# A change to a kernel

A Trainium2 kernel in Tile for eight cores. Each change is traced through the code before it is run; then its result is given, and at the end why.

## The inputs

From the reference program:

~~~python
kernel_name = 'mk_prb_d1_jaxref_r8_2837e1'
~~~

The reference program's inputs, by name, type and shape, before any split over the cores:

~~~text
L0_attn_hidden_states: bfloat16 [8, 512, 128]
L0_attn_Wq: bfloat16 [128, 128]
L0_attn_bq: bfloat16 [128]
L0_attn_Wk: bfloat16 [128, 128]
L0_attn_bk: bfloat16 [128]
L0_attn_Wv: bfloat16 [128, 128]
L0_attn_bv: bfloat16 [128]
L0_attn_Wo: bfloat16 [128, 128]
L0_attn_bo: bfloat16 [128]
L0_attn_Wpk: bfloat16 [128, 128]
L0_attn_bpk: bfloat16 [128]
L0_attn_Wpq: bfloat16 [128, 128]
L0_attn_bpq: bfloat16 [128]
L0_attn_rel_emb: bfloat16 [64, 128]
L0_attn_ln_g: bfloat16 [128]
L0_attn_ln_b: bfloat16 [128]
L0_ffn_router_w: bfloat16 [8, 128]
L0_ffn_w1_w: bfloat16 [8, 512, 128]
L0_ffn_w1_b: bfloat16 [8, 512]
L0_ffn_w2_w: bfloat16 [8, 128, 512]
L0_ffn_w2_b: bfloat16 [8, 128]
L0_ffn_wg_w: bfloat16 [8, 512, 128]
L0_ffn_wg_b: bfloat16 [8, 512]
~~~

## The kernel

This version passes the check below. Parts that the changes do not touch are left out, as marked.

~~~python
import ml_dtypes
import numpy as np
import concourse.bass as bass
from concourse import mybir
BF = mybir.dt.bfloat16
F32 = mybir.dt.float32
ACTF = mybir.ActivationFunctionType
ALU = mybir.AluOpType
AX = mybir.AxisListType
NH, HD, S, H = 16, 8, 512, 128
E, F = 8, 512
SCALE = float(1.0 / np.sqrt(np.float32(24.0)))
# ... lines 13 to 22 left out
UZ = 383
UY = 191
WZ = 368
WY = 176
GROUPS = [(0, 0), (0, 1), (1, 0), (1, 1)]
def make_consts():
# ... lines 29 to 31 left out
    parts["ident"] = np.eye(128)
    oh1 = np.zeros((128, UZ))
    for u in range(UZ):
        oh1[bucket(191 - u), u] = 1
    oh2 = np.zeros((128, UY))
    for u in range(UY):
        oh2[bucket(u - 95), u] = 1
    parts["oh1"] = oh1
    parts["oh2"] = oh2
    perm = np.zeros((128, 128))
    for i in range(128):
        perm[(i % 16) * 8 + i // 16, i] = 1
    parts["perm"] = perm
    n1 = 256 + UZ + UY
    for t in range(2):
        for rot in range(2):
# ... lines 48 to 51 left out
            for i in range(128):
                if h[i] // 8 == t:
                    base = ((h[i] % 8) * 16 + 32 * rot) % 128
# ... lines 55 to 58 left out
            parts["sel%d%d" % (t, rot)] = sel
            parts["r8%d%d" % (t, rot)] = r8
            parts["m63%d%d" % (t, rot)] = m63
            parts["m0%d%d" % (t, rot)] = m0
# ... lines 63 to 69 left out
        if r < 8:
            mm[i] = 1
        elif 9 <= r <= 11:
            s = r - 9
            mm[i] = (k // 32 == s)
            ind[i] = (x >= 32 * s + 96)
        elif 12 <= r <= 14:
            s = r - 11
            mm[i] = (k // 32 == s)
            ind[i] = (x < 32 * s - 64)
    parts["mmid"] = mm
    parts["ind"] = ind
    sz = np.zeros((128, 128))
    for j in range(4):
        sz[32 * j + 8, 32 * j: 32 * j + 32] = 1
    parts["selz"] = sz
    for gi, (t, par) in enumerate(GROUPS):
        so = np.zeros((128, 128))
        for j in range(4):
            for dd in range(8):
                so[8 * (8 * t + par + 2 * j) + dd, 32 * j + dd] = 1
        parts["selo%d" % gi] = so
    parts["dmask"] = (15 - p[:, None] // 8 == np.arange(16)[None, :]).astype(np.float64)
    off = {}
    cur = 0
    cols = []
    for n, a in parts.items():
        off[n] = (cur, a.shape[1])
        cur += a.shape[1]
        cols.append(a)
    cb = np.concatenate(cols, 1).astype(ml_dtypes.bfloat16)
    cf = np.zeros((128, 3), np.float32)
    for par in range(2):
        cf[:, par] = ((p // 16) % 2 == par)
    cf[:, 2] = (row == 8)
    return cb, off, cf, n1
def input_shard_spec():
    return {"L0_attn_hidden_states": (("core_a", "core_b", "hbm"), None, None)}
def ppos(c, q):
    if c == 0:
        return q + 64
    if c == 1:
        return q if q < 64 else (q + 704 if q < 320 else q + 256)
    if c == 2:
        return q + 1792 if q < 192 else (q + 1344 if q < 448 else q + 2048)
    return q + 1984
PIECES = [(0, 0, 512), (1, 0, 64), (1, 64, 320), (1, 320, 512), (2, 0, 192), (2, 192, 448), (2, 448, 512),
          (3, 0, 512)]
def kernel(tc, ins, outs):
    nc = tc.nc
    cbn, off, cfn, n1 = make_consts()
    cb_d = nc.inline_tensor(cbn, name="const_bf")
    cf_d = nc.inline_tensor(cfn, name="const_f32")
    g = {k.replace("L0_", ""): v for k, v in ins.items()}
    out = outs[0]
    with tc.sbuf_pool(name="sb", bufs=1) as sb, \
            tc.sbuf_pool(name="wk", bufs=3) as wk, \
            tc.sbuf_pool(name="pp", bufs=8) as pp, \
            tc.psum_pool(name="pu", bufs=3) as pu, \
            tc.psum_pool(name="pg", bufs=2) as pg, \
            tc.tile_pool(name="dr", bufs=1, space=bass.MemoryType.DRAM) as dr, \
            tc.manual_schedule():
        def T(shape, dt, name):
            return sb.tile(shape, dt, name=name, tag=name)
        def unit():
            return pu.tile([128, 2, 512], F32, name="unit", tag="unit")
        def bank(dt=F32, n=512):
            return pg.tile([128, n], dt, name="bank", tag="bank")
        rel = T([64, 128], BF, "rel")
        xt = T([128, 4, 128], BF, "xt")
        cb = T([128, cbn.shape[1]], BF, "cb")
        cf = T([128, 3], F32, "cf")
        lng = T([64, 128], BF, "lng")
        lnb = T([64, 128], BF, "lnb")
        W = {n: T([128, 128], BF, n) for n in ["Wq", "Wk", "Wpk", "Wpq", "Wv", "Wo"]}
        cols = T([128, 4], BF, "cols")
        rows = T([1, 3, 128], BF, "rows")
        rwn = T([8, 128], BF, "rwn")
        b2 = T([8, 128], BF, "b2")
        bn_ = T([32, 2, 128], BF, "bn")
# ... lines 150 to 167 stand in the diff
        nc.vector.memset(onesq[:], 1.0)
        epsc = T([128, 8], F32, "epsc")
        nc.vector.memset(epsc[:], -0.5)
        wT = {}
        def load_expert(e):
            for n in ("wg", "w1"):
                wT[n, e] = T([128, 1, 512], BF, "%sT%d" % (n, e))
                nc.sync.dma_start_transpose(wT[n, e][:], g["ffn_%s_w" % n][e])
            wT["w2", e] = T([128, 4, 128], BF, "w2T%d" % e)
            nc.sync.dma_start_transpose(wT["w2", e][:], g["ffn_w2_w"][e])
        def C(n, rows_=128):
            o, w = off[n]
            return cb[0:rows_, o:o + w]
        rst = T([64, 6], F32, "rst")
        rmv = T([64, 2], F32, "rmv")
        st = T([128, 4, 6], F32, "st")
        mv = T([128, 4, 2], F32, "mv")
        rve = T([64, 1], F32, "rve")
        ve = T([128, 4], F32, "ve")
        rrs = T([64, 1], F32, "rrs")
        rs = T([128, 4], F32, "rs")
        nc.vector.bn_stats(rst[:], rel[:])
        nc.vector.bn_aggr(rmv[:], rst[:])
        nc.vector.tensor_scalar(rve[:], rmv[:, 1:2], 1e-5, None, op0=ALU.add)
        nc.gpsimd.tensor_tensor(out=rrs[:], in0=rve[:], in1=epsc[0:64, 0:1], op=ALU.pow)
        for c in range(4):
            nc.vector.bn_stats(st[:, c, :], xt[:, c, :])
        for c in range(4):
# ... lines 196 to 205 stand in the diff
        nc.gpsimd.dma_start(out=rows[:, 2, :], in_=g["attn_bo"][None, :])
        V1 = T([128, 4, 16, 32], BF, "V1")
        nc.gpsimd.memset(V1[:], 1.0)
        NBK = 3
        BKs = [T([128, 32 * 32 + 16], BF, "BK%d" % i) for i in range(NBK)]
# ... lines 211 to 305 stand in the diff
        nc.tensor.matmul(pl[:, 32:40], lhsT=onesq[:], rhs=rwT, start=True, stop=True)
        lg = T([128, 5, 8], F32, "lg")
        nc.vector.tensor_copy(lg[:], pl[:, 0:40].rearrange("p (c e) -> p c e", c=5))
        mrs = T([128, 4], F32, "mrs")
        nc.vector.tensor_tensor(out=mrs[:], in0=mv[:, :, 0], in1=rs[:], op=ALU.mult)
        lg2 = T([128, 2, 4, 8], F32, "lg2")
        nc.vector.tensor_tensor(out=lg2[:, 0], in0=lg[:, 0:4, :], in1=rs[:, :, None].to_broadcast([128, 4, 8]),
# ... lines 313 to 352 stand in the diff
            for rot in range(2):
# ... lines 354 to 395 stand in the diff
            g1 = (32 * j + 32) % 128
            un = unit()
            def mm(o, c, v, rot, q0, q1, start):
                b = g1 if rot else g0
                nc.tensor.matmul(o, lhsT=KA[v, t, par][b:b + 32, 128 * c:128 * c + 128],
                                 rhs=QB[t, rot][b:b + 32, 64 + q0:64 + q1], start=start, stop=True,
                                 skip_group_check=True, tile_position=(b, 0))
            mm(un[:, 0, 0:320], 0, "low", 1, 192, 512, True)
            mm(un[:, 1, 192:512], 3, "up", 0, 0, 320, True)
            mm(un[:, 0, 320:512], 1, "low", 1, 320, 512, False)
            mm(un[:, 1, 0:192], 2, "up", 0, 0, 192, False)
            P = pp.tile([128, 2560], BF, name="P", tag="P")
            p = P[:]
            nc.scalar.activation(bass.AP(p.tensor, p.offset + 256, [list(p.ap[0]), [1536, 2], [1, 512]]), un[:],
                                 ACTF.Exp, scale=SCALE)
            return P
        def expand(gi, j, n):
            hh = 8 * GROUPS[gi][0] + GROUPS[gi][1] + 2 * j
            BQ = wk.tile([128, 16, 32], BF, name="BQ", tag="BQ")
            nc.vector.tensor_tensor(out=BQ[:], in0=BQc[:, hh, None, :].to_broadcast([128, 16, 32]),
                                    in1=C("dmask")[:, :, None].to_broadcast([128, 16, 32]), op=ALU.mult)
            BK = BKs[n % NBK]
            nc.gpsimd.tensor_tensor(out=BK[:, 0:1024].rearrange("p (a x) -> p a x", a=32)[:, :, 16:32],
                                    in0=BKc[:, hh, :, None].to_broadcast([128, 32, 16]),
                                    in1=C("dmask")[:, None, :].to_broadcast([128, 32, 16]), op=ALU.mult)
            return BQ, BK
        def mid(gi, j, BQ, BK, P):
            t, par = GROUPS[gi]
            g0 = 32 * j
            g1 = (32 * j + 32) % 128
            un = unit()
            def mm(o, c, v, rot, rhs, start):
                b = g1 if rot else g0
                nc.tensor.matmul(o, lhsT=KA[v, t, par][b:b + 32, 128 * c:128 * c + 128], rhs=rhs, start=start,
                                 stop=False, skip_group_check=True, tile_position=(b, 0))
            qa = QM[t, 0][g0:g0 + 32]
            qb = QM[t, 1][g1:g1 + 32]
            ba = QB[t, 0][g0:g0 + 32]
            bb = QB[t, 1][g1:g1 + 32]
            mm(un[:, 0, 0:64], 1, "up", 0, ba[:, 64:128], True)
            mm(un[:, 1, 448:512], 2, "low", 1, bb[:, 64 + 448:64 + 512], True)
            mm(un[:, 0, 64:128], 0, "mid0", 0, qa[:, 0, 64:128], False)
            mm(un[:, 1, 384:448], 3, "mid1", 1, qb[:, 3, 0:64], False)
            for c in range(3):
                mm(un[:, 0, 128 * c + 128:128 * c + 256], c + 1, "mid0", 0, qa[:, c + 1, :], False)
                mm(un[:, 1, 128 * c:128 * c + 128], c, "mid1", 1, qb[:, c, :], False)
            for o in range(-64, 192, 16):
                c0 = 1 if o < 0 else 0
                c1 = 3 if o >= 128 else 4
                b, col = (0, o + 64) if o < 64 else (1, o - 64)
                ov = un[:, b, :].rearrange("p (c x) -> p c x", c=4)[:, c0:c1, col:col + 16]
                a0 = 8 * c0 + o // 16
                n = c1 - c0
                rhs = BQ[:, :, a0:a0 + 8 * (n - 1) + 1:8].rearrange("p r c -> p c r")
                nc.tensor.matmul(ov, lhsT=Z[gi, j][:, 176 - o:176 - o + 128], rhs=rhs, start=False, stop=False,
                                 skip_group_check=True)
            for c in range(4):
                for i in range(2):
                    seq = []
                    for s in range(4):
                        lo = 32 * s - 64
                        lo = max(lo, 0) if c == 0 else lo
                        seq.append((s, 0, lo, 64))
                    for s in (3, 2, 1, 0):
                        hi = 32 * s + 96
                        hi = min(hi, 128) if c == 3 else hi
                        seq.append((s, 1, 64, hi))
                    for s, b, lo, hi in seq:
                        col = 128 * c + (lo + 64 if b == 0 else lo - 64)
                        y = lo - 32 * s - 16 * i + 80
                        a = 32 * (8 * c + 2 * s + i)
                        st_ = 16 if i == 0 else 0
                        nc.tensor.matmul(un[32 * s:32 * s + 32, b, col:col + hi - lo],
                                         lhsT=BK[:, a + st_:a + st_ + 32], rhs=ZZ[gi, j][:, y:y + hi - lo],
                                         start=False, stop=(i == 1), skip_group_check=True,
                                         tile_position=(0, 32 * s))
            p = P[:]
            nc.scalar.activation(bass.AP(p.tensor, p.offset, [list(p.ap[0]), [128, 2], [768, 4], [1, 128]]),
                                 un[:].rearrange("p b (c x) -> p b c x", c=4), ACTF.Exp, scale=SCALE)
        ctxT = {}
        def pv(gi, Ps):
            t, par = GROUPS[gi]
            pvb = bank()
            for c, q0, q1 in PIECES:
                for j in range(4):
                    h = 8 * t + par + 2 * j
                    a = ppos(c, q0)
                    nc.tensor.matmul(pvb[32 * j:32 * j + 32, q0:q1], lhsT=V1[:, c, h, :], rhs=Ps[j][:, a:a + q1 - q0],
                                     start=(c == 0), stop=(c == 3), skip_group_check=True, tile_position=(0, 32 * j))
            cz = wk.tile([128, 512], BF, name="cz", tag="cz")
            nc.vector.tensor_copy(cz[:], pvb[:])
            zb = bank()
            nc.tensor.matmul(zb[:], lhsT=C("selz"), rhs=cz[:], start=True, stop=True)
            rz = wk.tile([128, 512], F32, name="rz", tag="rz")
            nc.vector.reciprocal(rz[:], zb[:])
            ctxT[gi] = T([128, 4, 128], BF, "ctxT%d" % gi)
            nc.vector.tensor_tensor(out=ctxT[gi][:], in0=pvb[:].rearrange("p (x c) -> p c x", c=4),
                                    in1=rz[:].rearrange("p (x c) -> p c x", c=4), op=ALU.mult)
        acc = T([128, 4, 128], F32, "acc")
        def ffn_in(e, fc, hT):
            u = unit()
            nc.tensor.matmul(u[:, 0, :], lhsT=wT["wg", e][:, 0, 128 * fc:128 * fc + 128], rhs=xnT[:],
                             start=True, stop=True)
            nc.tensor.matmul(u[:, 1, :], lhsT=wT["w1", e][:, 0, 128 * fc:128 * fc + 128], rhs=xnT[:],
                             start=True, stop=True)
            y = wk.tile([128, 512], BF, name="y", tag="y")
            i = 4 * e + fc
# ... lines 503 to 509 stand in the diff
                for fc in range(4):
# ... lines 511 to 543 stand in the diff
            for fc in range(4):
# ... lines 545 to 621 stand in the diff
~~~

## The check

Each version is built for the chip and then run in the instruction-level simulator with its race detector on. The run must end, and the outputs must be finite and agree with the reference within bounds. A version can fail by a data race, a semaphore race, a deadlock, NaN or inf, wrong values, a read of memory that it has not written, or a refusal by the build. The simulator fills memory that was never written with NaN and refuses most reads of bytes that still belong to an earlier tile. Tile gives a tile its slot at its first write; tiles of one tag take their slots in the order in which the code first writes them, while other ready work may be reordered; a deadlock over slots is found when the kernel is built.

## Change 1, to the kernel above

~~~diff
--- before.py
+++ after.py
@@ -150,18 +150,15 @@
         nc.sync.dma_start(out=xt[:], in_=g["attn_hidden_states"][0].rearrange("(p c) d -> p c d", p=128))
         nc.scalar.dma_start(out=rel[:], in_=g["attn_rel_emb"][:, :])
         nc.sync.dma_start(out=cb[:, 0:n1], in_=cb_d[:, 0:n1])
+        nc.scalar.dma_start(out=W["Wk"][:], in_=g["attn_Wk"][:, :])
+        nc.gpsimd.dma_start(out=rwn[:], in_=g["ffn_router_w"][:, :])
+        nc.gpsimd.dma_start(out=bn_[:, 0, :], in_=g["ffn_wg_b"].rearrange("e (c p) -> (e c) p", p=128))
+        nc.gpsimd.dma_start(out=bn_[:, 1, :], in_=g["ffn_w1_b"].rearrange("e (c p) -> (e c) p", p=128))
+        nc.scalar.dma_start(out=W["Wq"][:], in_=g["attn_Wq"][:, :])
         nc.scalar.dma_start(out=lng[:], in_=g["attn_ln_g"][None, :].to_broadcast([64, 128]))
-        nc.sync.dma_start(out=W["Wk"][:], in_=g["attn_Wk"][:, :])
         nc.scalar.dma_start(out=lnb[:], in_=g["attn_ln_b"][None, :].to_broadcast([64, 128]))
-        nc.sync.dma_start(out=W["Wq"][:], in_=g["attn_Wq"][:, :])
         nc.scalar.dma_start(out=W["Wpk"][:], in_=g["attn_Wpk"][:, :])
         nc.scalar.dma_start(out=W["Wpq"][:], in_=g["attn_Wpq"][:, :])
-        nc.scalar.dma_start(out=cols[:, 0:1], in_=g["attn_bq"][:, None])
-        nc.scalar.dma_start(out=cols[:, 1:2], in_=g["attn_bk"][:, None])
-        nc.sync.dma_start(out=rows[:, 0, :], in_=g["attn_bpk"][None, :])
-        nc.sync.dma_start(out=rows[:, 1, :], in_=g["attn_bpq"][None, :])
-        nc.sync.dma_start(out=cb[:, n1:], in_=cb_d[:, n1:])
-        nc.sync.dma_start(out=cf[:], in_=cf_d[:, :])
         ones = T([1, 512], BF, "ones")
         nc.vector.memset(ones[:], 1.0)
         onesq = T([128, 128], BF, "onesq")
@@ -196,10 +193,12 @@
             nc.vector.bn_aggr(mv[:, c, :], st[:, c, :])
         nc.vector.tensor_scalar(ve[:], mv[:, :, 1], 1e-5, None, op0=ALU.add)
         nc.gpsimd.tensor_tensor(out=rs[:], in0=ve[:], in1=epsc[:, 0:4], op=ALU.pow)
-        nc.gpsimd.dma_start(out=rwn[:], in_=g["ffn_router_w"][:, :])
+        nc.gpsimd.dma_start(out=cols[:, 0:1], in_=g["attn_bq"][:, None])
+        nc.gpsimd.dma_start(out=cols[:, 1:2], in_=g["attn_bk"][:, None])
+        nc.gpsimd.dma_start(out=rows[:, 0, :], in_=g["attn_bpk"][None, :])
+        nc.gpsimd.dma_start(out=rows[:, 1, :], in_=g["attn_bpq"][None, :])
+        nc.gpsimd.dma_start(out=cf[:], in_=cf_d[:, :])
         nc.gpsimd.dma_start(out=W["Wv"][:], in_=g["attn_Wv"][:, :])
-        nc.gpsimd.dma_start(out=bn_[:, 0, :], in_=g["ffn_wg_b"].rearrange("e (c p) -> (e c) p", p=128))
-        nc.gpsimd.dma_start(out=bn_[:, 1, :], in_=g["ffn_w1_b"].rearrange("e (c p) -> (e c) p", p=128))
         nc.gpsimd.dma_start(out=b2[:], in_=g["ffn_w2_b"][:, :])
         nc.gpsimd.dma_start(out=W["Wo"][:], in_=g["attn_Wo"][:, :])
         nc.gpsimd.dma_start(out=cols[:, 2:3], in_=g["attn_bv"][:, None])
@@ -211,95 +210,46 @@
         for b in BKs:
             nc.gpsimd.memset(b[:], 0.0)
         load_expert(0)
+        nc.sync.dma_start(out=cb[:, n1:], in_=cb_d[:, n1:])
+        load_expert(1)
+        Wp = {}
+        for n in ("Wk", "Wq"):
+            Wp[n] = T([128, 128], BF, n + "p")
+            nc.scalar.copy(Wp[n][:].rearrange("c (d h) -> c h d", d=8), W[n][:].rearrange("c (h d) -> c h d", d=8))
         re0 = T([64, 128], F32, "re0")
         nc.vector.tensor_scalar(re0[:], rel[:], rmv[:, 0:1], rrs[:, 0:1], op0=ALU.subtract, op1=ALU.mult)
         nc.vector.tensor_tensor(out=re0[:], in0=re0[:], in1=lng[:], op=ALU.mult)
         reb = T([64, 128], BF, "reb")
         nc.vector.tensor_tensor(out=reb[:], in0=re0[:], in1=lnb[:], op=ALU.add)
-        pr = bank(BF, 1024)
-        nc.tensor.transpose(pr[:, 0:64], reb[:], C("ident", 64)[:, 0:64])
-        reT = T([128, 64], BF, "reT")
-        nc.scalar.copy(reT[:], pr[:, 0:64])
         xn = T([128, 4, 128], BF, "xn")
         for c in range(4):
             nc.vector.tensor_scalar(xn[:, c, :], xt[:, c, :], mv[:, c, 0:1], rs[:, c:c + 1],
                                     op0=ALU.subtract, op1=ALU.mult)
-        ppo = bank()
-        for i, n in enumerate(["Wpk", "Wpq"]):
-            o = ppo[0:64, 128 * i:128 * i + 128]
-            nc.tensor.matmul(o, lhsT=reT[:], rhs=W[n][:], start=True, stop=False)
-            nc.tensor.matmul(o, lhsT=ones[:, 0:64], rhs=rows[:, i, :], start=False, stop=True)
-        pos = T([64, 256], BF, "pos")
-        nc.scalar.copy(pos[:].rearrange("p (i d h) -> p i h d", i=2, d=8),
-                       ppo[0:64, 0:256].rearrange("p (i h d) -> p i h d", i=2, d=8))
+        pT2 = bank(BF, 1024)
+        for c in range(4):
+            nc.tensor.transpose(pT2[:, 128 * c:128 * c + 128], xt[:, c, :], C("ident"))
+        nc.tensor.transpose(pT2[:, 512:520], rwn[:], C("ident", 8)[:, 0:8])
+        nc.tensor.transpose(pT2[:, 520:552], bn_[:, 0, :], C("ident", 32)[:, 0:32])
+        nc.tensor.transpose(pT2[:, 552:584], bn_[:, 1, :], C("ident", 32)[:, 0:32])
         pT = bank(BF, 1024)
         for c in range(4):
             nc.tensor.transpose(pT[:, 128 * c:128 * c + 128], xn[:, c, :], C("ident"))
         xnT = T([128, 512], BF, "xnT")
         xnN = T([128, 512], BF, "xnN")
         xnP = xnN[:].rearrange("p (a r) -> p r a", r=16)
-        pe = unit()
-        nc.tensor.matmul(pe[:, 0, 0:UZ], lhsT=pos[:, 0:128], rhs=C("oh1", 64), start=True, stop=True)
-        nc.tensor.matmul(pe[:, 1, 0:UY], lhsT=pos[:, 128:256], rhs=C("oh2", 64), start=True, stop=True)
+        nc.vector.tensor_copy(xnT[:], pT[:, 0:512])
+        xTr = T([128, 584], BF, "xTr")
+        nc.scalar.copy(xTr[:], pT2[:, 0:584])
         nc.vector.tensor_copy(xnN[:].rearrange("q (p c) -> q p c", c=4),
                               pT[:, 0:512].rearrange("q (c p) -> q p c", c=4))
-        nc.vector.tensor_copy(xnT[:], pT[:, 0:512])
-        pE = T([128, UZ + UY], BF, "pE")
-        pkE = pE[:, 0:UZ]
-        pqE = pE[:, UZ:UZ + UY]
-        nc.scalar.copy(pkE, pe[:, 0, 0:UZ])
-        nc.vector.tensor_copy(pqE, pe[:, 1, 0:UY])
-        p_d = dr.tile([128, UZ + UY], BF, name="p_d", tag="p_d")
-        nc.sync.dma_start(out=p_d[:, :], in_=pE[:])
-        colf = T([128, 4], F32, "colf")
-        pcl = bank()
-        nc.tensor.matmul(pcl[:, 0:2], lhsT=C("perm"), rhs=cols[:, 0:2], start=True, stop=True)
-        nc.vector.tensor_copy(colf[:, 0:2], pcl[:, 0:2])
-        pcol = T([128, 2], F32, "pcol")
-        Wp = {}
-        for n in ("Wk", "Wq"):
-            Wp[n] = T([128, 128], BF, n + "p")
-            nc.gpsimd.tensor_copy(Wp[n][:].rearrange("c (d h) -> c h d", d=8),
-                                  W[n][:].rearrange("c (h d) -> c h d", d=8))
-        pqk = unit()
-        nc.tensor.matmul(pqk[:, 1, :], lhsT=Wp["Wk"][:], rhs=xnP, start=True, stop=True)
-        nc.tensor.matmul(pqk[:, 0, :], lhsT=Wp["Wq"][:], rhs=xnP, start=True, stop=True)
-        kp = T([128, 512], BF, "kp")
-        qp = T([128, 512], BF, "qp")
-        nc.scalar.activation(kp[:], pqk[:, 1, :], ACTF.Identity, bias=colf[:, 1:2])
-        nc.vector.tensor_scalar(qp[:], pqk[:, 0, :], colf[:, 0:1], None, op0=ALU.add)
-        q_d = dr.tile([16, 128, 32], BF, name="q_d", tag="q_d")
-        k_d = dr.tile([16, 128, 32], BF, name="k_d", tag="k_d")
-        nc.scalar.dma_start(out=bass.AP(k_d[:, :, :].tensor, 15 * 4096, [[32, 128], [-4096, 16], [1, 32]]), in_=kp[:].rearrange("p (r a) -> p r a", r=16))
-        nc.scalar.dma_start(out=bass.AP(q_d[:, :, :].tensor, 15 * 4096, [[32, 128], [-4096, 16], [1, 32]]), in_=qp[:].rearrange("p (r a) -> p r a", r=16))
-        nc.vector.tensor_copy(pcol[:, 0:1], pqE[:, UY - 1:UY])
-        nc.vector.tensor_copy(pcol[:, 1:2], pqE[:, 0:1])
-        BQc = T([128, 16, 32], BF, "BQc")
-        BKc = T([128, 16, 32], BF, "BKc")
-        Z, ZZ = {}, {}
-        def fetch_qk():
-            for dst, d in ((BKc, k_d), (BQc, q_d)):
-                nc.scalar.dma_start(out=dst[:].rearrange("p h a -> p (h a)"),
-                                    in_=d[:, :, :].rearrange("r (d h) a -> (r d) (h a)", d=8))
-        def fetch(gi, j, eng):
-            t, par = GROUPS[gi]
-            h = 8 * t + par + 2 * j
-            z = T([128, UZ + WY], BF, "Z%d" % h)
-            eng.dma_start(out=z[:], in_=bass.AP(p_d[:, :].tensor, h * (UZ + UY),
-                                                [[1, 16], [16 * (UZ + UY), 8], [1, UZ + WY]]))
-            Z[gi, j] = z
-            ZZ[gi, j] = z[:, UZ:UZ + WY]
-        pT2 = bank(BF, 1024)
-        for c in range(4):
-            nc.tensor.transpose(pT2[:, 128 * c:128 * c + 128], xt[:, c, :], C("ident"))
-        nc.tensor.transpose(pT2[:, 512:520], rwn[:], C("ident", 8)[:, 0:8])
-        nc.tensor.transpose(pT2[:, 520:552], bn_[:, 0, :], C("ident", 32)[:, 0:32])
-        nc.tensor.transpose(pT2[:, 552:584], bn_[:, 1, :], C("ident", 32)[:, 0:32])
-        xTr = T([128, 584], BF, "xTr")
-        nc.vector.tensor_copy(xTr[:], pT2[:, 0:584])
         rwT = xTr[:, 512:520]
         bgf = T([128, 64], F32, "bgf")
         nc.vector.tensor_copy(bgf[:], xTr[:, 520:584])
+        lgt = T([128, 4, 8], F32, "lgt")
+        mx = T([128, 4, 8], F32, "mx")
+        ex = T([128, 4, 8], F32, "ex")
+        gt = T([128, 4, 8], F32, "gt")
+        gtb = T([128, 4, 8], BF, "gtb")
         pl = bank()
         for c in range(4):
             nc.tensor.matmul(pl[:, 8 * c:8 * c + 8], lhsT=xTr[:, 128 * c:128 * c + 128], rhs=rwT, start=True, stop=True)
@@ -313,40 +263,106 @@
                                 op=ALU.mult)
         nc.vector.tensor_tensor(out=lg2[:, 1], in0=lg[:, 4:5, :].to_broadcast([128, 4, 8]),
                                 in1=mrs[:, :, None].to_broadcast([128, 4, 8]), op=ALU.mult)
-        lgt = T([128, 4, 8], F32, "lgt")
         nc.vector.tensor_tensor(out=lgt[:], in0=lg2[:, 0], in1=lg2[:, 1], op=ALU.subtract)
-        mx = T([128, 4, 8], F32, "mx")
         for c in range(4):
             nc.vector.max(mx[:, c, :], lgt[:, c, :])
-        ex = T([128, 4, 8], F32, "ex")
         nc.vector.tensor_tensor(out=ex[:], in0=lgt[:], in1=mx[:, :, 0:1].to_broadcast([128, 4, 8]), op=ALU.subtract)
         nc.scalar.activation(ex[:], ex[:], ACTF.Exp)
+        def gates():
+            sm = T([128, 4], F32, "sm")
+            nc.vector.reduce_sum(sm[:], ex[:], axis=AX.X)
+            nc.vector.reciprocal(sm[:], sm[:])
+            mk = T([128, 4, 8], F32, "mk")
+            nc.vector.tensor_tensor(out=mk[:], in0=lgt[:], in1=mx[:, :, 1:2].to_broadcast([128, 4, 8]), op=ALU.is_ge)
+            nc.vector.tensor_tensor(out=gt[:], in0=ex[:], in1=mk[:], op=ALU.mult)
+            nc.vector.tensor_tensor(out=gt[:], in0=gt[:], in1=sm[:, :, None].to_broadcast([128, 4, 8]), op=ALU.mult)
+            nc.vector.tensor_copy(gtb[:], gt[:])
+        pE = T([128, UZ + UY], BF, "pE")
+        pkE = pE[:, 0:UZ]
+        pqE = pE[:, UZ:UZ + UY]
+        p_d = dr.tile([128, UZ + UY], BF, name="p_d", tag="p_d")
+        pcol = T([128, 2], F32, "pcol")
+        reT = T([128, 64], BF, "reT")
+        pos = T([64, 256], BF, "pos")
+        def pos1():
+            pr = bank(BF, 1024)
+            nc.tensor.transpose(pr[:, 0:64], reb[:], C("ident", 64)[:, 0:64])
+            nc.scalar.copy(reT[:], pr[:, 0:64])
+        def pos2():
+            ppo = bank()
+            for i, n in enumerate(["Wpk", "Wpq"]):
+                o = ppo[0:64, 128 * i:128 * i + 128]
+                nc.tensor.matmul(o, lhsT=reT[:], rhs=W[n][:], start=True, stop=False)
+                nc.tensor.matmul(o, lhsT=ones[:, 0:64], rhs=rows[:, i, :], start=False, stop=True)
+            nc.scalar.copy(pos[:].rearrange("p (i d h) -> p i h d", i=2, d=8),
+                           ppo[0:64, 0:256].rearrange("p (i h d) -> p i h d", i=2, d=8))
+        def pos3():
+            pe = unit()
+            nc.tensor.matmul(pe[:, 0, 0:UZ], lhsT=pos[:, 0:128], rhs=C("oh1", 64), start=True, stop=True)
+            nc.tensor.matmul(pe[:, 1, 0:UY], lhsT=pos[:, 128:256], rhs=C("oh2", 64), start=True, stop=True)
+            nc.scalar.copy(pkE, pe[:, 0, 0:UZ])
+            nc.scalar.copy(pqE, pe[:, 1, 0:UY])
+            nc.sync.dma_start(out=p_d[:, :], in_=pE[:])
+            nc.vector.tensor_copy(pcol[:, 0:1], pqE[:, UY - 1:UY])
+            nc.vector.tensor_copy(pcol[:, 1:2], pqE[:, 0:1])
+        colf = T([128, 4], F32, "colf")
+        kp = T([128, 512], BF, "kp")
+        qp = T([128, 512], BF, "qp")
+        q_d = dr.tile([16, 128, 32], BF, name="q_d", tag="q_d")
+        k_d = dr.tile([16, 128, 32], BF, name="k_d", tag="k_d")
+        BQc = T([128, 16, 32], BF, "BQc")
+        BKc = T([128, 16, 32], BF, "BKc")
+        def kq1():
+            pcl = bank()
+            nc.tensor.matmul(pcl[:, 0:2], lhsT=C("perm"), rhs=cols[:, 0:2], start=True, stop=True)
+            nc.scalar.copy(colf[:, 0:2], pcl[:, 0:2])
+            pqk = unit()
+            nc.tensor.matmul(pqk[:, 1, :], lhsT=Wp["Wk"][:], rhs=xnP, start=True, stop=True)
+            nc.tensor.matmul(pqk[:, 0, :], lhsT=Wp["Wq"][:], rhs=xnP, start=True, stop=True)
+            nc.scalar.activation(kp[:], pqk[:, 1, :], ACTF.Identity, bias=colf[:, 1:2])
+            nc.scalar.activation(qp[:], pqk[:, 0, :], ACTF.Identity, bias=colf[:, 0:1])
+            for d, a in ((k_d, kp), (q_d, qp)):
+                nc.sync.dma_start(out=bass.AP(d[:, :, :].tensor, 15 * 4096, [[32, 128], [-4096, 16], [1, 32]]),
+                                  in_=a[:].rearrange("p (r a) -> p r a", r=16))
+        def fetch_qk():
+            for dst, d in ((BKc, k_d), (BQc, q_d)):
+                nc.sync.dma_start(out=dst[:].rearrange("p h a -> p (h a)"),
+                                  in_=d[:, :, :].rearrange("r (d h) a -> (r d) (h a)", d=8))
+        Z, ZZ = {}, {}
+        def fetch(gi, j, eng):
+            t, par = GROUPS[gi]
+            h = 8 * t + par + 2 * j
+            z = T([128, UZ + WY], BF, "Z%d" % h)
+            eng.dma_start(out=z[:], in_=bass.AP(p_d[:, :].tensor, h * (UZ + UY),
+                                                [[1, 16], [16 * (UZ + UY), 8], [1, UZ + WY]]))
+            Z[gi, j] = z
+            ZZ[gi, j] = z[:, UZ:UZ + WY]
         QB, QM, KA = {}, {}, {}
-        def prep_mm(t):
-            qn = qp[:].rearrange("p (r a) -> p a r", r=16)
-            kn = kp[:].rearrange("p (r a) -> p a r", r=16)
+        qn = qp[:].rearrange("p (r a) -> p a r", r=16)
+        kn = kp[:].rearrange("p (r a) -> p a r", r=16)
+        KB, EX, EV = {}, {}, {}
+        def prepA(t):
             pc = bank()
             for rot in range(2):
                 s = C("sel%d%d" % (t, rot))
                 nc.tensor.matmul(pc[:, 2 * rot:2 * rot + 1], lhsT=s, rhs=pkE[:, 0:1], start=True, stop=True)
                 nc.tensor.matmul(pc[:, 2 * rot + 1:2 * rot + 2], lhsT=s, rhs=pkE[:, UZ - 1:UZ], start=True, stop=True)
-            kb = T([128, 4], F32, "kb%d" % t)
-            nc.vector.tensor_copy(kb[:], pc[:, 0:4])
-            exm = {}
+            KB[t] = T([128, 4], F32, "kb%d" % t)
+            nc.scalar.copy(KB[t][:], pc[:, 0:4])
             for v, rot in (("up", 0), ("low", 1)):
                 e_ = T([128, 128], BF, "ex%s%d" % (v, t))
                 nc.vector.scalar_tensor_tensor(out=e_[:], in0=C("r8%d%d" % (t, rot)),
                                                scalar=pcol[:, (1 - rot):(2 - rot)],
                                                in1=C("sel%d%d" % (t, rot)), op0=ALU.mult, op1=ALU.add)
-                exm[v] = e_
+                EX[t, v] = e_
             for rot in range(2):
                 e_ = T([128, 128], BF, "exm%d%d" % (t, rot))
                 nc.vector.scalar_tensor_tensor(out=e_[:], in0=C("m63%d%d" % (t, rot)), scalar=pcol[:, 0:1],
                                                in1=C("sel%d%d" % (t, rot)), op0=ALU.mult, op1=ALU.add)
                 nc.vector.scalar_tensor_tensor(out=e_[:], in0=C("m0%d%d" % (t, rot)), scalar=pcol[:, 1:2], in1=e_[:],
                                                op0=ALU.mult, op1=ALU.add)
-                exm["mid%d" % rot] = e_
-            mul = {"p": kb}
+                EX[t, "mid%d" % rot] = e_
+        def prepB(t):
             ku = unit()
             nc.tensor.matmul(ku[:, 0, :], lhsT=C("sel%d0" % t), rhs=qn, start=True, stop=True)
             nc.tensor.matmul(ku[:, 1, :], lhsT=C("sel%d1" % t), rhs=qn, start=True, stop=True)
@@ -354,42 +370,42 @@
                 qb = T([128, 640], BF, "QB%d%d" % (t, rot))
                 nc.gpsimd.memset(qb[:, 0:64], 0.0)
                 nc.gpsimd.memset(qb[:, 576:640], 0.0)
-                if t == 0 and rot == 0:
-                    nc.scalar.activation(qb[:, 64:576], ku[:, rot, :], ACTF.Identity, bias=cf[:, 2:3])
-                else:
-                    nc.vector.tensor_scalar(qb[:, 64:576], ku[:, rot, :], cf[:, 2:3], None, op0=ALU.add)
+                nc.scalar.activation(qb[:, 64:576], ku[:, rot, :], ACTF.Identity, bias=cf[:, 2:3])
                 QB[t, rot] = qb
-            kl = unit()
-            nc.tensor.matmul(kl[:, 0, :], lhsT=exm["low"][:], rhs=kn, start=True, stop=True)
-            nc.tensor.matmul(kl[:, 1, :], lhsT=exm["up"][:], rhs=kn, start=True, stop=True)
-            ev = {}
-            ev["low"] = T([128, 512], BF, "kal%d" % t)
-            ev["up"] = T([128, 512], BF, "kau%d" % t)
-            if t == 0:
-                nc.scalar.activation(ev["low"][:], kl[:, 0, :], ACTF.Identity, bias=kb[:, 2:3])
-                nc.scalar.activation(ev["up"][:], kl[:, 1, :], ACTF.Identity, bias=kb[:, 1:2])
-            else:
-                nc.vector.tensor_scalar(ev["low"][:], kl[:, 0, :], kb[:, 2:3], None, op0=ALU.add)
-                nc.vector.tensor_scalar(ev["up"][:], kl[:, 1, :], kb[:, 1:2], None, op0=ALU.add)
-            km = unit()
-            nc.tensor.matmul(km[:, 0, :], lhsT=exm["mid0"][:], rhs=kn, start=True, stop=True)
-            nc.tensor.matmul(km[:, 1, :], lhsT=exm["mid1"][:], rhs=kn, start=True, stop=True)
-            for rot in range(2):
                 qm = T([128, 4, 128], BF, "QM%d%d" % (t, rot))
-                nc.vector.tensor_tensor(
-                    out=qm[:], in0=QB[t, rot][:, 128 * rot:128 * rot + 512].rearrange("p (c x) -> p c x", c=4),
+                nc.gpsimd.tensor_tensor(
+                    out=qm[:], in0=qb[:, 128 * rot:128 * rot + 512].rearrange("p (c x) -> p c x", c=4),
                     in1=C("ind")[:, None, 128 * rot:128 * rot + 128].to_broadcast([128, 4, 128]), op=ALU.add)
                 QM[t, rot] = qm
+        def prepC(t):
+            kl = unit()
+            nc.tensor.matmul(kl[:, 0, :], lhsT=EX[t, "low"][:], rhs=kn, start=True, stop=True)
+            nc.tensor.matmul(kl[:, 1, :], lhsT=EX[t, "up"][:], rhs=kn, start=True, stop=True)
+            for i, v in enumerate(("low", "up")):
+                EV[t, v] = T([128, 512], BF, "ka%s%d" % (v, t))
+                b = KB[t][:, 2:3] if v == "low" else KB[t][:, 1:2]
+                nc.scalar.activation(EV[t, v][:], kl[:, i, :], ACTF.Identity, bias=b)
+        def prepD(t):
+            km = unit()
+            nc.tensor.matmul(km[:, 0, :], lhsT=EX[t, "mid0"][:], rhs=kn, start=True, stop=True)
+            nc.tensor.matmul(km[:, 1, :], lhsT=EX[t, "mid1"][:], rhs=kn, start=True, stop=True)
+            for rot in range(2):
                 e_ = T([128, 512], BF, "kam%d%d" % (t, rot))
                 nc.vector.tensor_tensor(out=e_[:].rearrange("p (c k) -> p c k", c=4),
                                         in0=km[:, rot, :].rearrange("p (c k) -> p c k", c=4),
                                         in1=C("mmid")[:, None, :].to_broadcast([128, 4, 128]), op=ALU.mult)
-                ev["mid%d" % rot] = e_
-            for par in range(2):
-                for v in ("low", "up", "mid0", "mid1"):
-                    kk = T([128, 512], BF, "KA%s%d%d" % (v, t, par))
-                    nc.vector.tensor_scalar(kk[:], ev[v][:], cf[:, par:par + 1], None, op0=ALU.mult)
-                    KA[v, t, par] = kk
+                EV[t, "mid%d" % rot] = e_
+        def prepE(t, par):
+            for v in ("low", "up", "mid0", "mid1"):
+                kk = T([128, 512], BF, "KA%s%d%d" % (v, t, par))
+                nc.gpsimd.tensor_scalar(kk[:], EV[t, v][:], cf[:, par:par + 1], 1.0, op0=ALU.mult, op1=ALU.mult)
+                KA[v, t, par] = kk
+        def values():
+            pv_ = bank()
+            for c in range(4):
+                nc.tensor.matmul(pv_[:, 128 * c:128 * c + 128], lhsT=xnN[:, 128 * c:128 * c + 128],
+                                 rhs=W["Wv"][:], start=True, stop=True)
+            nc.scalar.copy(V1[:, :, :, 0:8], pv_[:].rearrange("p (c h d) -> p c h d", c=4, h=16))
         def far(gi, j):
             t, par = GROUPS[gi]
             g0 = 32 * j
@@ -503,7 +519,7 @@
             nc.scalar.activation(y[:], u[:, 0, :], ACTF.Gelu, bias=bgf[:, i:i + 1])
             nc.vector.scalar_tensor_tensor(out=hT[:, fc, :], in0=u[:, 1, :], scalar=bgf[:, 32 + i:33 + i], in1=y[:],
                                            op0=ALU.add, op1=ALU.mult)
-        def ffn_out(e, hT, half=None):
+        def ffn_out(e, hT, last=None):
             pe_ = bank()
             cs = range(4)
             for c in cs:
@@ -511,33 +527,74 @@
                     nc.tensor.matmul(pe_[:, 128 * c:128 * c + 128], lhsT=hT[:, fc, 128 * c:128 * c + 128],
                                      rhs=wT["w2", e][:, fc, :], start=(fc == 0), stop=(fc == 3),
                                      skip_group_check=True)
-            ys = wk.tile([128, 4, 128], F32, name="ys", tag="ys")
+            if last:
+                for c in cs:
+                    nc.vector.scalar_tensor_tensor(out=last[c // 2][:, c % 2, :], in0=pe_[:, 128 * c:128 * c + 128],
+                                                   scalar=gt[:, c, e:e + 1], in1=acc[:, c, :],
+                                                   op0=ALU.mult, op1=ALU.add)
+                return
+            ys = wk.tile([128, 2, 128], F32, name="ys", tag="ys")
             for c in cs:
-                nc.scalar.activation(ys[:, c, :], pe_[:, 128 * c:128 * c + 128], ACTF.Copy, scale=gt[:, c, e:e + 1])
-            nc.gpsimd.tensor_tensor(out=acc[:], in0=acc[:], in1=ys[:], op=ALU.add)
+                if c < 2:
+                    nc.vector.scalar_tensor_tensor(out=acc[:, c, :], in0=pe_[:, 128 * c:128 * c + 128],
+                                                   scalar=gt[:, c, e:e + 1], in1=acc[:, c, :],
+                                                   op0=ALU.mult, op1=ALU.add)
+                else:
+                    nc.scalar.activation(ys[:, c - 2, :], pe_[:, 128 * c:128 * c + 128], ACTF.Copy,
+                                         scale=gt[:, c, e:e + 1])
+            nc.gpsimd.tensor_tensor(out=acc[:, 2:4, :], in0=acc[:, 2:4, :], in1=ys[:], op=ALU.add)
         def new_h():
             return wk.tile([128, 4, 512], BF, name="hT", tag="hT")
-        fetch_qk()
-        for j in range(4):
-            fetch(0, j, nc.sync)
-        prep_mm(0)
-        load_expert(1)
-        sm = T([128, 4], F32, "sm")
-        nc.vector.reduce_sum(sm[:], ex[:], axis=AX.X)
-        nc.vector.reciprocal(sm[:], sm[:])
-        mk = T([128, 4, 8], F32, "mk")
-        nc.vector.tensor_tensor(out=mk[:], in0=lgt[:], in1=mx[:, :, 1:2].to_broadcast([128, 4, 8]), op=ALU.is_ge)
-        gt = T([128, 4, 8], F32, "gt")
-        nc.vector.tensor_tensor(out=gt[:], in0=ex[:], in1=mk[:], op=ALU.mult)
-        nc.vector.tensor_tensor(out=gt[:], in0=gt[:], in1=sm[:, :, None].to_broadcast([128, 4, 8]), op=ALU.mult)
-        gtb = T([128, 4, 8], BF, "gtb")
-        nc.vector.tensor_copy(gtb[:], gt[:])
-        pv_ = bank()
-        for c in range(4):
-            nc.tensor.matmul(pv_[:, 128 * c:128 * c + 128], lhsT=xnN[:, 128 * c:128 * c + 128],
-                             rhs=W["Wv"][:], start=True, stop=True)
-        nc.vector.tensor_copy(V1[:, :, :, 0:8], pv_[:].rearrange("p (c h d) -> p c h d", c=4, h=16))
-        E_PRE = 1
+        def acc0():
+            pgt = bank(BF, 1024)
+            for c in range(4):
+                nc.tensor.transpose(pgt[0:8, 128 * c:128 * c + 128], gtb[:, c, :], C("ident"))
+            gT = T([8, 512], BF, "gT")
+            nc.vector.tensor_copy(gT[:], pgt[0:8, 0:512])
+            pb2 = bank()
+            for c in range(4):
+                nc.tensor.matmul(pb2[:, 128 * c:128 * c + 128], lhsT=gT[:, 128 * c:128 * c + 128], rhs=b2[:],
+                                 start=True, stop=True)
+            nc.vector.tensor_tensor(out=acc[:], in0=pb2[:].rearrange("p (c d) -> p c d", c=4), in1=xt[:], op=ALU.add)
+        WoE = T([128, 4, 128], BF, "WoE")
+        brow = T([1, 128], BF, "brow")
+        def outproj0():
+            pw = bank()
+            for gi in range(4):
+                nc.tensor.matmul(pw[:, 128 * gi:128 * gi + 128], lhsT=C("selo%d" % gi), rhs=W["Wo"][:],
+                                 start=True, stop=True)
+            nc.scalar.copy(WoE[:], pw[:].rearrange("p (g d) -> p g d", g=4))
+            pb = bank()
+            nc.tensor.matmul(pb[0:1, 0:128], lhsT=cols[:, 2:3], rhs=W["Wo"][:], start=True, stop=False)
+            nc.tensor.matmul(pb[0:1, 0:128], lhsT=ones[:, 0:1], rhs=rows[:, 2, :], start=False, stop=True)
+            nc.scalar.copy(brow[:], pb[0:1, 0:128])
+        def outproj():
+            po = bank()
+            for c in range(4):
+                o = po[:, 128 * c:128 * c + 128]
+                nc.tensor.matmul(o, lhsT=ones[:, 0:128], rhs=brow[:], start=True, stop=False, skip_group_check=True)
+                for gi in range(4):
+                    nc.tensor.matmul(o, lhsT=ctxT[gi][:, c, :], rhs=WoE[:, gi, :], start=False, stop=(gi == 3),
+                                     skip_group_check=True)
+            nc.vector.tensor_tensor(out=acc[:], in0=po[:].rearrange("p (c d) -> p c d", c=4), in1=acc[:], op=ALU.add)
+        def zfetch(gi):
+            for j in range(4):
+                fetch(gi, j, nc.sync)
+        E_PRE = 6
+        side = {
+            0: [pos1, kq1, gates, pos2],
+            1: [acc0, pos3, lambda: prepA(0), lambda: prepB(0)],
+            2: [lambda: prepC(0), lambda: prepD(0), lambda: prepE(0, 0), values],
+            3: [lambda: prepA(1), lambda: prepB(1), lambda: prepC(1), lambda: prepD(1)],
+            4: [outproj0, lambda: prepE(0, 1), None, None],
+            5: [None, None, lambda: prepE(1, 0), lambda: prepE(1, 1)],
+        }
+        loads = {0: [lambda: load_expert(2)],
+                 1: [fetch_qk, lambda: zfetch(0), lambda: load_expert(3)],
+                 2: [lambda: load_expert(4), lambda: zfetch(1)],
+                 3: [lambda: load_expert(5), lambda: zfetch(2)],
+                 4: [lambda: load_expert(6), lambda: zfetch(3)],
+                 5: [lambda: load_expert(7)]}
         pend = None
         for e in range(E_PRE):
             hT = new_h()
@@ -545,77 +602,46 @@
                 ffn_in(e, fc, hT)
                 if fc == 1 and pend:
                     ffn_out(*pend)
+                f = side[e][fc]
+                if f:
+                    f()
+            for f in loads[e]:
+                f()
             pend = (e, hT)
-        for gi in range(1, 4):
-            for j in range(4):
-                fetch(gi, j, nc.sync)
-            load_expert(2 * gi)
-            load_expert(2 * gi + 1)
         seq = [(gi, j) for gi in range(4) for j in range(4)]
+        exq = {0: expand(*seq[0], 0), 1: expand(*seq[1], 1)}
+        ffn_out(*pend)
         Pt = {}
         Pt[0] = far(*seq[0])
         Pt[1] = far(*seq[1])
-        exq = {0: expand(*seq[0], 0), 1: expand(*seq[1], 1)}
         for n, (gi, j) in enumerate(seq):
-            if n == 1:
-                ffn_out(*pend) if False else None
             mid(gi, j, *exq.pop(n), Pt[n])
             if n + 2 < 16:
                 exq[n + 2] = expand(*seq[n + 2], n + 2)
                 Pt[n + 2] = far(*seq[n + 2])
-            if n == 2:
-                prep_mm(1)
             if n % 4 == 1 and n > 4:
                 pv(gi - 1, [Pt[4 * (gi - 1) + k_] for k_ in range(4)])
-        pgt = bank(BF, 1024)
-        for c in range(4):
-            nc.tensor.transpose(pgt[0:8, 128 * c:128 * c + 128], gtb[:, c, :], C("ident"))
-        gT = T([8, 512], BF, "gT")
-        nc.vector.tensor_copy(gT[:], pgt[0:8, 0:512])
-        pb2 = bank()
-        for c in range(4):
-            nc.tensor.matmul(pb2[:, 128 * c:128 * c + 128], lhsT=gT[:, 128 * c:128 * c + 128], rhs=b2[:],
-                             start=True, stop=True)
-        nc.vector.tensor_tensor(out=acc[:], in0=pb2[:].rearrange("p (c d) -> p c d", c=4), in1=xt[:], op=ALU.add)
+        mine = [T([128, 2, 128], BF, "mine%d" % i) for i in range(2)]
+        pend = None
         for e in range(E_PRE, E):
             hT = new_h()
             for fc in range(4):
                 ffn_in(e, fc, hT)
-                if fc == 1:
+                if fc == 1 and pend:
                     ffn_out(*pend)
                 if e == E_PRE and fc == 0:
                     pv(3, [Pt[12 + k_] for k_ in range(4)])
+                if e == E_PRE + 1 and fc == 2:
+                    outproj()
             pend = (e, hT)
-            if e == E_PRE + 1:
-                WoE = []
-                pw = bank()
-                for gi in range(4):
-                    nc.tensor.matmul(pw[:, 128 * gi:128 * gi + 128], lhsT=C("selo%d" % gi), rhs=W["Wo"][:],
-                                     start=True, stop=True)
-                WoE = T([128, 4, 128], BF, "WoE")
-                nc.vector.tensor_copy(WoE[:], pw[:].rearrange("p (g d) -> p g d", g=4))
-                pb = bank()
-                nc.tensor.matmul(pb[0:1, 0:128], lhsT=cols[:, 2:3], rhs=W["Wo"][:], start=True, stop=False)
-                nc.tensor.matmul(pb[0:1, 0:128], lhsT=ones[:, 0:1], rhs=rows[:, 2, :], start=False, stop=True)
-                brow = T([1, 128], BF, "brow")
-                nc.vector.tensor_copy(brow[:], pb[0:1, 0:128])
-            if e == E_PRE + 2:
-                po = bank()
-                for c in range(4):
-                    o = po[:, 128 * c:128 * c + 128]
-                    nc.tensor.matmul(o, lhsT=ones[:, 0:128], rhs=brow[:], start=True, stop=False, skip_group_check=True)
-                    for gi in range(4):
-                        nc.tensor.matmul(o, lhsT=ctxT[gi][:, c, :], rhs=WoE[:, gi, :], start=False, stop=(gi == 3),
-                                         skip_group_check=True)
-                att = T([128, 4, 128], F32, "att")
-                nc.vector.tensor_copy(att[:], po[:].rearrange("p (c d) -> p c d", c=4))
-                nc.gpsimd.tensor_tensor(out=acc[:], in0=acc[:], in1=att[:], op=ALU.add)
-        ffn_out(*pend)
-        mine = T([128, 512], BF, "mine")
-        nc.vector.tensor_copy(mine[:], acc[:].rearrange("p c d -> p (c d)"))
-        every = T([128, 8, 512], BF, "every")
-        with tc.collective(replica_groups=[list(range(8))], shared_outs=[every[:]], sems=1) as cc:
-            (recv,) = cc.sems
-            cc.remote_dma_broadcast_einops(every[:], mine[:], remote_sem=recv, repeat="R p f -> S p R f")
-            cc.wait_inc(recv, 16, acquire=[every[:]])
-        nc.sync.dma_start(out=out.rearrange("b (p c) d -> p b (c d)", p=128), in_=every[:])
+        ffn_out(*pend, last=mine)
+        every = [T([128, 8, 256], BF, "every%d" % i) for i in range(2)]
+        ov = out.rearrange("b (p c) d -> p b (c d)", p=128)
+        with tc.collective(replica_groups=[list(range(8))], shared_outs=[e_[:] for e_ in every], sems=2) as cc:
+            for i in range(2):
+                cc.remote_dma_broadcast_einops(every[i][:], mine[i][:].rearrange("p c d -> p (c d)"),
+                                               remote_sem=cc.sems[i], repeat="R p f -> S p R f")
+            for i in range(2):
+                cc.wait_inc(cc.sems[i], 16, acquire=[every[i][:]])
+        for i in range(2):
+            (nc.sync if i == 0 else nc.scalar).dma_start(out=ov[:, :, 256 * i:256 * i + 256], in_=every[i][:])
~~~

### Trace

1. Hunks in order.
 - Input loads: `Wk` and `Wq` move to the scalar queue, `rwn` and `bn_` to gpsimd; `cols`, `rows`, `cf` and `cb[:, n1:]` leave this block.
 - After `rs`: `cols`, `rows`, `cf` are loaded on gpsimd.
 - Prologue: expert 1 is loaded early, `Wp` is permuted on ScalarE, `pT2` precedes `pT`; position, q/k and gate work become functions `pos1..3`, `kq1`, `gates`.
 - `prep_mm` is split into `prepA..E`; `QM` and `KA` are now made on GpSimd; `values` fills `V1`.
 - `ffn_out`: two column blocks on VectorE, two on ScalarE, plus a `last` form; `ys` halves.
 - Driver: `E_PRE` 1 to 6, `side` and `loads` tables, `acc0`, `outproj0`, `outproj`.
 - Ending: `mine` and `every` in two tiles, two semaphores, two output DMAs.

2. Does every moved load still precede its reader? `cols[:, 0:2]` is read in `kq1`, `rows[:, i, :]` in `pos2`, `cf` in `prepB` and `prepE`; all three loads are traced before `load_expert(0)`. The constants before `n1` are 256+383+191 = 830 columns: `ident` 128, `oh1` 383, `oh2` 191, `perm` 128 also sum to 830. The prologue's `ident` and `perm` therefore come from the first DMA, and `sel`, `mmid`, `dmask` from `cb[:, n1:]`, traced after `load_expert(0)` and before any use. Every byte read has a writer under its name.

3. Prologue banks. `pg` has two slots. `pT2` takes one, `pT` the other, and `pl` waits for `pT2`, whose one reader is `nc.scalar.copy(xTr[:], pT2[:, 0:584])`, traced before `pl`. `pT` is read by two VectorE copies, also before the next bank `pr` in `pos1`. No slot waits on an instruction placed behind it.

4. Driver by hand, e=0. fc=0: `ffn_in(0,0)`, `pos1`. fc=1: `pend` is None, then `kq1`. fc=2: `gates` writes `gt`, `gtb`. fc=3: `pos2`. Then `load_expert(2)`.
 e=1. fc=0: `acc0` transposes `gtb` and writes all of `acc`. fc=1: `ffn_out(0)` reads `gt` and `acc`, both written; then `pos3` writes `pE`, `pcol`, stores `p_d`. fc=2: `prepA(0)` reads `pkE`, `pcol`. fc=3: `prepB(0)` reads `qn`. Loads: `fetch_qk` after the `kq1` stores, `zfetch(0)` after the `p_d` store.
 e=2: `prepC(0)` uses `EX[0,"low"]` and `KB[0]`; `prepD(0)`; `prepE(0,0)` finds all four `EV`; `values`.
 e=3 prepares t=1. e=4: `outproj0`, `prepE(0,1)`. e=5: `prepE(1,0)`, `prepE(1,1)`, `load_expert(7)`. The four `(t, par)` pairs exist before the first `mid`.

5. Is some expert omitted or added twice? `ffn_out` runs for 0..4 at e=1..5, for 5 after the two `expand` calls, then `pend = None`. At e=6 nothing is pending; at e=7, fc=1 expert 6 is added; after the loop expert 7 goes out with `last=mine`. Each is counted once.

6. Does the attention result reach `mine`? `pv(0..2)` run at n=5, 9, 13; `pv(3)` at e=6, fc=0. `outproj` at e=7, fc=2 reads `ctxT[0..3]`, `WoE`, `brow`, and adds into `acc` after expert 6's `ffn_out`. The final call reads this `acc`.

7. `ffn_out` lets VectorE and ScalarE read one bank `pe_`. Could they collide? The Trainium skill's PSUM page says reads against reads by two engines on one bank and quadrant raise the collision error. Tile's bank tracker serializes any pair of two engines on one bank of a tensor, and `pe_` is one tile. On `acc`, VectorE touches blocks 0 and 1 and GpSimd 2:4; later whole-tile uses overlap and receive edges from the access history. The collision question closes there.

8. Slot cycles in the main part. `unit` has three slots, and each unit's evacuation is traced in the same function that fills it. `bank`: `pv` holds `pvb` while `zb` is live, which is two; `acc0` holds `pgt` then `pb2`, with `pgt` read before `pb2` is filled. `BQ` has three slots: at trip n, `expand(n+2)` comes after `mid(n)` read slot n, so at most n, n+1, n+2 are held. `BKs[(n+2) % 3]` was last read by `mid(n-1)`. `P` has eight: at n=5 `Pt[0..7]` exist, `pv(0)` frees four, `Pt[8]` comes at n=6; at n=13 `Pt[15]` is the last. No cycle.

9. New operands. GpSimd `tensor_tensor` for `qm` reads `qb` and `ind`; `tensor_scalar` for `kk` reads `EV` and `cf`: all in SBUF, so the no-PSUM rule holds. `mine` is bf16 in SBUF written from PSUM by VectorE, one PSUM input only. `Wp` copies on ScalarE stay in SBUF. The bias columns of `cf` and `colf` are `[128,1]`, as ACTIVATE accepts.

10. DRAM round trips. `fetch_qk` moves from scalar to sync together with the stores. Queue order would not protect it: the Trainium skill's DMA page says two DMAs through one engine are not ordered, only the completion semaphore is. The tiles `k_d`, `q_d`, `p_d` are tile handles, so Tile's history adds that wait. Bounds of `fetch` at h=15: 15·574 + 112·574 + 15 + 558 = 127·574 + 573, the last element of 128·574.

11. Transposes: all `dma_start_transpose` calls sit on sync, one stream, and the last is traced at e=5, long before the collective. Space: `att` goes, `ys` halves, `every` keeps 8 KiB in two tiles; growth is absent.

12. The ending. Could one half's arrival satisfy the other half's wait? `cc.sems[i]` differs per half, each `wait_inc(cc.sems[i], 16, acquire=[every[i][:]])` keeps the count one broadcast had, and both tiles are in `shared_outs`. Sends read `mine[0]` and `mine[1]`, each fully written (c = 0,1 and 2,3). Output slices 0:256 and 256:512 are disjoint and cover the row.

13. Forecast: no fault was found in order, slots, operands or coverage. The riskiest new access is the two-half broadcast, closed by one semaphore per half with its own `acquire`; next is the shared read of `pe_`, closed by same-bank serialization. A pass is expected.

Verdict before the run: it passes the check (chance of passing: 82 in 100).

### Result

The version passed the check.

## Why change 1 passed

A near version read memory that it had not written, or went out of bounds:

~~~text
concourse.bass_interp.WorkerFailure: Worker process crashed during simulation: 1 (exit code 1), 2 (exit code 1), 3 (exit code 1), 4 (exit code 1), 5 (exit code 1), 6 (exit code 1), 7 (exit code 1), 8 (exit code 1)
Worker 1 raised RuntimeError: Attempt to read data for sbuf tensor acc_273 (id: 70) accessed memory that's uninitialized
(The other workers' errors are in this exception's `raised`, and on stderr.)
~~~

From that version to this one:

~~~diff
--- before.py
+++ after.py
@@ -583,6 +583,6 @@
         E_PRE = 6
         side = {
-            0: [pos1, pos2, gates, pos3],
-            1: [kq1, acc0, lambda: prepA(0), lambda: prepB(0)],
+            0: [pos1, kq1, gates, pos2],
+            1: [acc0, pos3, lambda: prepA(0), lambda: prepB(0)],
             2: [lambda: prepC(0), lambda: prepD(0), lambda: prepE(0, 0), values],
             3: [lambda: prepA(1), lambda: prepB(1), lambda: prepC(1), lambda: prepD(1)],
~~~

The place most easily broken is the first read of `acc`. In this change expert 0 no longer finishes into an `acc` that was filled in straight-line code; the fill is now one entry in the `side` table. In the driver loop, `ffn_out(*pend)` runs at `fc == 1` before `f = side[e][fc]` is called, so at e=1 the entry for fc=0 runs before expert 0's `ffn_out`, and the entry for fc=1 runs after it.

`1: [acc0, pos3, ...` puts `acc0` at fc=0. Its last line writes all of `acc` from `pb2` and `xt`, and only then does `ffn_out(0)` read `acc[:, c, :]` and `acc[:, 2:4, :]`. `gates`, at e=0 fc=2, has already written the `gtb` that `acc0` transposes.

The near version had `1: [kq1, acc0, ...`, so `acc0` came after `ffn_out(0)` at the same fc. Its message names `acc_273` as uninitialized, which fits exactly: the add read an `acc` that nothing had written. The deciding rule comes from the code and the message: dependencies follow the order in which accesses are traced, so a read traced before any write of the tile gets no producer.

The trace in hindsight. The forecast was right. Step 4 decided it: `acc0` at e=1 fc=0 "writes all of `acc`", then "`ffn_out(0)` reads `gt` and `acc`, both written". Step 13 nevertheless ranked the two-half broadcast as riskiest. Step 8's "each unit's evacuation is traced in the same function that fills it" holds in `ffn_in`, `mid`, `far` and the other printed functions, so it stands. Step 11's "growth is absent" was not added up; names such as `kal`/`kau` are only renamed, `ys` halves and `att` goes, so no false value is shown. One detail of step 1 is false: `rwn` and `bn_` do not move "to gpsimd", since the removed lines already load them with `nc.gpsimd.dma_start`; they only move earlier, which does not touch the forecast. The pass settles slots when the kernel is built, and bounds and the collective in the simulator only; a chip was not run.

To carry over. When straight-line initialization of an accumulator moves into a per-iteration schedule table, check within the same iteration whether the first accumulate is called before or after the table entry that fills it.
